# A change to a kernel

A Trainium2 kernel in Tile for eight cores. Each change is traced through the code before it is run; then its result is given, and at the end why.

## The inputs

From the reference program:

~~~python
kernel_name = 'mk_adaln_d1_jaxref_r4_e1c3d7'
~~~

The reference program's inputs, by name, type and shape, before any split over the cores:

~~~text
L0_attn_X: bfloat16 [4, 1024, 512]
L0_attn_Wq: bfloat16 [512, 512]
L0_attn_bq: bfloat16 [512]
L0_attn_Wk: bfloat16 [512, 512]
L0_attn_bk: bfloat16 [512]
L0_attn_Wv: bfloat16 [512, 512]
L0_attn_bv: bfloat16 [512]
L0_attn_Wo: bfloat16 [512, 512]
L0_attn_bo: bfloat16 [512]
L0_ffn_gate_w: bfloat16 [512, 64]
L0_ffn_bias: bfloat16 [64]
L0_ffn_w_gate: bfloat16 [64, 512, 192]
L0_ffn_w_up: bfloat16 [64, 512, 192]
L0_ffn_w_down: bfloat16 [64, 192, 512]
L0_ffn_ws_gate: bfloat16 [512, 192]
L0_ffn_ws_up: bfloat16 [512, 192]
L0_ffn_ws_down: bfloat16 [192, 512]
L0_c: bfloat16 [4, 512]
L0_wmod: bfloat16 [512, 3072]
~~~

## The kernel

This version passes the check below.

~~~python
import numpy as np
import ml_dtypes
from concourse import mybir, bass
F32 = mybir.dt.float32
BF = mybir.dt.bfloat16
F16 = mybir.dt.float16
I32 = mybir.dt.int32
U32 = mybir.dt.uint32
ACT = mybir.ActivationFunctionType
OP = mybir.AluOpType
AX = mybir.AxisListType
GRP = [list(range(8))]
ALL8 = ("core_a", "core_b", "hbm")
def input_shard_spec():
    return {
        "L0_attn_X": (("core_a", "core_b"), None, None),
        "L0_attn_Wq": ("hbm", None),
        "L0_attn_Wk": ("hbm", None),
        "L0_attn_Wv": ("hbm", None),
        "L0_attn_bq": ("hbm",),
        "L0_attn_bk": ("hbm",),
        "L0_attn_bv": ("hbm",),
        "L0_wmod": (None, ALL8),
        "L0_ffn_w_gate": (ALL8, None, None),
        "L0_ffn_w_up": (ALL8, None, None),
        "L0_ffn_w_down": (ALL8, None, None),
    }
def exchange(tc, out, in_, rearrange=None, repeat=None):
    with tc.collective(replica_groups=GRP, shared_outs=[out], sems=1) as cc:
        (recv,) = cc.sems
        n = cc.remote_dma_broadcast_einops(out, in_, remote_sem=recv, rearrange=rearrange, repeat=repeat)
        cc.wait_inc(recv, n, acquire=[out])
def kernel(tc, ins, outs):
    nc = tc.nc
    g = {k.replace("L0_attn_", "").replace("L0_ffn_", "").replace("L0_", ""): v for k, v in ins.items()}
    out = outs[0]
    bfnp = ml_dtypes.bfloat16
    pid = nc.vector.partition_id()
    my_b = pid >> 1
    def const(pool, name, arr, dt, eng=None):
        npdt = {F32: np.float32, BF: bfnp, F16: np.float16}[dt]
        t = nc.inline_tensor(np.ascontiguousarray(arr.astype(npdt)), name="c_" + name)
        s = pool.tile(list(arr.shape), dt, name=name)
        (eng or nc.sync).dma_start(s[:], t[:])
        return s
    import contextlib
    with contextlib.ExitStack() as st:
        keep = st.enter_context(tc.sbuf_pool(name="keep", bufs=1))
        ps = st.enter_context(tc.psum_pool(name="ps", bufs=2))
        dram = st.enter_context(tc.tile_pool(name="dram", bufs=1, space=bass.MemoryType.DRAM))
        def psm():
            return ps.tile([128, 512], F32, name="sm", bufs=3)
        modb = keep.tile([128, 4, 2048], F32, name="modb")
        x_all = keep.tile([128, 8, 512], BF, name="x_all")
        WoT = keep.tile([128, 4, 512], BF, name="WoT")
        o_all = [keep.tile([128, 8, 128], F16, name=f"o_all{h}") for h in range(2)]
        s1 = contextlib.ExitStack()
        p1 = s1.enter_context(tc.sbuf_pool(name="ph1", bufs=1))
        s0 = contextlib.ExitStack()
        p0 = s0.enter_context(tc.sbuf_pool(name="ph0", bufs=1, side="right"))
        w2 = s0.enter_context(tc.sbuf_pool(name="w2", bufs=2, side="right"))
        mh = keep.tile([128, 8], F32, name="mh")
        nc.vector.memset(mh[:], -0.5)
        wz = p0.tile([128, 512], BF, name="wz")
        nc.vector.memset(wz[:], 0.0)
        dmy2 = p0.tile([128, 8], F32, name="dmy2")
        nc.scalar.activation(dmy2[:], mh[:], ACT.Exp)
        c_sb = p0.tile([4, 512], BF, name="c_sb")
        nc.sync.dma_start(c_sb[:], g["c"][:, :])
        qi = np.arange(128)
        NEG = -1e30
        cst = np.concatenate([np.eye(128), np.where(qi[None, :] > qi[:, None], NEG, 0.0), np.where(qi[:, None] > qi[None, :], NEG, 0.0)], axis=1)
        cb3 = const(keep, "cb3", cst, BF)
        ib, mS, mT = cb3[:, 0:128], cb3[:, 128:256], cb3[:, 256:384]
        x_sb = p0.tile([128, 8, 512], BF, name="x_sb")
        xr = g["X"][0].rearrange("(t p) d -> p t d", p=128)
        nc.sync.dma_start(x_sb[:, 0:2], xr[:, 0:2])
        wm = p0.tile([128, 4, 384], BF, name="wm")
        nc.sync.dma_start(wm[:], g["wmod"][:, :].rearrange("(k p) n -> p k n", p=128))
        for q in range(1, 4):
            nc.sync.dma_start(x_sb[:, 2 * q:2 * q + 2], xr[:, 2 * q:2 * q + 2])
        w_sb = {}
        for nm in ("Wk", "Wq", "Wv"):
            w_sb[nm] = p0.tile([128, 2, 512], BF, name=nm + "s")
            nc.sync.dma_start(w_sb[nm][:], g[nm][:, :].rearrange("(o p) d -> p o d", p=128))
        bqk = p0.tile([128, 2, 2], BF, name="bqk")
        with nc.allow_non_contiguous_dma(reason="bias columns"):
            nc.sync.dma_start(bqk[:, 0, :], g["bq"][:].rearrange("(o p) -> p o", p=128))
            nc.sync.dma_start(bqk[:, 1, :], g["bk"][:].rearrange("(o p) -> p o", p=128))
        if_ = keep.tile([128, 128], F32, name="if_")
        ih = keep.tile([128, 128], F16, name="ih")
        nc.gpsimd.tensor_copy(if_[:], ib)
        nc.gpsimd.tensor_copy(ih[:], ib)
        dmy = p0.tile([128, 8], F32, name="dmy")
        nc.gpsimd.memset(dmy[:], 1.0)
        nc.gpsimd.tensor_tensor(dmy[:], dmy[:], mh[:], OP.pow)
        warm = ps.tile([128, 512], F32, name="tr", bufs=1)
        for i in range(14):
            nc.tensor.matmul(warm[:], wz[:, 0:128], wz[:], start=True, stop=True)
        hp = contextlib.ExitStack()
        hp.enter_context(tc.high_priority())
        pt = ps.tile([128, 4, 4], BF, name="sm", bufs=3)
        for i in range(4):
            nc.tensor.transpose(pt[:, i, :], c_sb[:, i * 128:i * 128 + 128], ib[0:4, 0:4])
        cT = p0.tile([128, 16], F32, name="cT")
        nc.vector.tensor_copy(cT[:], pt[:].rearrange("p k b -> p (k b)"))
        e0 = p0.tile([128, 16], F32, name="e0")
        nc.scalar.activation(e0[:], cT[:], ACT.Exp, scale=-1.0)
        nc.vector.tensor_scalar(e0[:], e0[:], 1.0, None, op0=OP.add)
        nc.vector.reciprocal(e0[:], e0[:])
        nc.vector.tensor_tensor(e0[:], e0[:], cT[:], OP.mult)
        sT = p0.tile([128, 2, 16], BF, name="sT")
        nc.vector.tensor_copy(sT[:, 0], e0[:])
        nc.vector.tensor_tensor(sT[:, 1], e0[:], sT[:, 0], OP.subtract)
        pm = psm()
        for j in range(3):
            for i in range(8):
                nc.tensor.matmul(pm[:, j * 4:j * 4 + 4], wm[:, i % 4, j * 128:j * 128 + 128], sT[:, i // 4, (i % 4) * 4:(i % 4) * 4 + 4],
                                 start=i == 0, stop=i == 7, skip_group_check=True)
        mod_mine = p0.tile([128, 12], F32, name="mod_mine")
        nc.vector.tensor_copy(mod_mine[:], pm[:, 0:12])
        modT = p0.tile([128, 8, 12], F32, name="modT")
        exchange(tc, modT[:], mod_mine[:], repeat="R p f -> S p R f")
        mv = modT[:].rearrange("p r f -> p (r f)").rearrange("p (c b) -> p c b", b=4)
        sc1 = p0.tile([128, 8, 5], F32, name="sc1")
        nc.vector.memset(sc1[:], 0.0)
        nc.vector.tensor_copy(sc1[:, :, 0:4], mv[:, 0:8, :])
        scb = p0.tile([128, 8, 1], F32, name="scb")
        nc.vector.tensor_copy(scb[:], sc1[:, :, bass.ds(my_b, 1)])
        nc.vector.tensor_scalar(scb[:, 4:8, :], scb[:, 4:8, :], 1.0, None, op0=OP.add)
        sah = p0.tile([128, 4, 2], BF, name="sah")
        nc.vector.tensor_copy(sah[:, :, 0:1], scb[:, 0:4, :])
        nc.vector.tensor_tensor(sah[:, :, 1:2], scb[:, 0:4, :], sah[:, :, 0:1], OP.subtract)
        mf = keep.tile([128, 4, 4, 4], F32, name="mf")
        t0 = p0.tile([128, 4, 4], F32, name="t0")
        for j, sec in ((0, 2), (3, 5)):
            src = mv[:, sec * 4:sec * 4 + 4, :].rearrange("p k b -> p b k")
            nc.vector.tensor_scalar(t0[:], src, 0.0, 2.0, op0=OP.is_ge, op1=OP.mult)
            nc.vector.tensor_scalar(t0[:], t0[:], -1.0, None, op0=OP.add)
            nc.vector.tensor_tensor(mf[:, j], src, t0[:], OP.mult)
            nc.vector.scalar_tensor_tensor(mf[:, j], mf[:, j], 0.25, t0[:], OP.max, OP.mult)
        nc.vector.tensor_copy(mf[:, 1], mv[:, 12:16, :].rearrange("p k b -> p b k"))
        nc.vector.tensor_scalar(mf[:, 2], mv[:, 16:20, :].rearrange("p k b -> p b k"), 1.0, None, op0=OP.add)
        pf = ps.tile([128, 512], F32, name="tr", bufs=1)
        nc.tensor.transpose(pf[0:64, 0:128], mf[:].rearrange("p s b k -> p (s b k)"), if_[:])
        mfT = p0.tile([64, 128], F32, name="mfT")
        nc.vector.tensor_copy(mfT[:], pf[0:64, 0:128])
        moddram = dram.tile([4, 4, 512], F32, name="moddram")
        nc.sync.dma_start(moddram[:].rearrange("s b f -> (s b f)").rearrange("(r f) -> r f", f=128), mfT[:])
        for j in range(4):
            nc.sync.dma_start(modb[:, :, j * 512:j * 512 + 512], moddram[j:j + 1, :, :].to_broadcast([128, 4, 512]))
        hp.close()
        for i in range(8):
            nc.tensor.matmul(warm[:], x_sb[:, 4, 0:128], x_sb[:, 5, :], start=True, stop=True)
        for i in range(10):
            nc.tensor.matmul(warm[:], x_sb[:, 6, 0:128], x_sb[:, 7, :], start=True, stop=True)
        exchange(tc, x_all[:], x_sb[:], rearrange="R p S f -> S p R f")
        wT = {}
        for nm in ("Wk", "Wq", "Wv"):
            wt = p0.tile([128, 4, 256], BF, name=nm + "T")
            pt = ps.tile([128, 4, 256], BF, name="sm", bufs=3)
            for k in range(4):
                for o in range(2):
                    nc.tensor.transpose(pt[:, k, o * 128:o * 128 + 128], w_sb[nm][:, o, k * 128:k * 128 + 128], ib)
            nc.scalar.copy(wt[:], pt[:])
            wT[nm] = wt
        st6 = p0.tile([128, 8, 6], F32, name="st6")
        mvr = p0.tile([128, 8, 2], F32, name="mvr")
        rstd = p0.tile([128, 8], F32, name="rstd")
        nmr = p0.tile([128, 8], F32, name="nmr")
        hhi = [p0.tile([128, 4, 512], F16, name=f"hhi{n}") for n in range(2)]
        hlo = [p0.tile([128, 4, 512], F16, name=f"hlo{n}") for n in range(2)]
        xn = [p0.tile([128, 512], F32, name="xn", bufs=8) for t in range(8)]
        for n in range(2):
            for t in range(4 * n, 4 * n + 4):
                nc.vector.bn_stats(st6[:, t, :], x_sb[:, t, :])
                nc.vector.bn_aggr(mvr[:, t, :], st6[:, t, :])
            ts = slice(4 * n, 4 * n + 4)
            nc.vector.tensor_scalar(rstd[:, ts], mvr[:, ts, 1], 1e-5, None, op0=OP.add)
            nc.gpsimd.tensor_tensor(rstd[:, ts], rstd[:, ts], mh[:, ts], OP.pow)
            nc.vector.scalar_tensor_tensor(nmr[:, ts], mvr[:, ts, 0], -1.0, rstd[:, ts], OP.mult, OP.mult)
            for t in range(4 * n, 4 * n + 4):
                if t % 2:
                    nc.vector.tensor_scalar(xn[t][:], x_sb[:, t, :], rstd[:, t:t + 1], nmr[:, t:t + 1], op0=OP.mult, op1=OP.add)
                else:
                    nc.scalar.activation(xn[t][:], x_sb[:, t, :], ACT.Identity, scale=rstd[:, t:t + 1], bias=nmr[:, t:t + 1])
            for k in range(4):
                if k % 2 == 0:
                    ptw = ps.tile([128, 2, 512], F32, name="big", bufs=2)
                pt = ptw[:, k % 2, :]
                for t in range(4):
                    nc.tensor.transpose(pt[:, t * 128:t * 128 + 128], xn[4 * n + t][:, k * 128:k * 128 + 128], if_[:])
                nc.scalar.activation(hhi[n][:, k, :], pt, ACT.Identity, scale=scb[:, 4 + k, :])
                nc.vector.scalar_tensor_tensor(hlo[n][:, k, :], pt, scb[:, 4 + k, :], hhi[n][:, k, :], OP.mult, OP.subtract)
        sc = float(32.0 ** -0.25)
        pb = psm()
        for qk, nm in ((0, "Wq"), (1, "Wk")):
            for o in range(2):
                for k in range(4):
                    nc.tensor.matmul(pb[:, (qk * 2 + o) * 2:(qk * 2 + o) * 2 + 2], wT[nm][:, k, o * 128:o * 128 + 128], sah[:, k, :], start=k == 0, stop=k == 3, skip_group_check=True)
        bqs = p0.tile([128, 2, 2], F32, name="bqs")
        nc.vector.tensor_reduce(bqs[:].rearrange("p a b -> p (a b)"), pb[:, 0:8].rearrange("p (a b) -> p a b", b=2), axis=AX.X, op=OP.add)
        nc.vector.tensor_tensor(bqs[:], bqs[:], bqk[:], OP.add)
        nc.vector.tensor_scalar(bqs[:], bqs[:], sc, None, op0=OP.mult)
        sar = p0.tile([128, 4, 2, 128], BF, name="sar")
        for k in range(4):
            nc.gpsimd.tensor_copy(sar[:, k], sah[:, k, :].unsqueeze(2).to_broadcast([128, 2, 128]))
        o_mine = [p1.tile([128, 8, 128], F16, name=f"o_mine{h}") for h in range(2)]
        QS = [p1.tile([97, 4, 1024], F16, name=f"QS{o}") for o in range(2)]
        KS = [p1.tile([97, 4, 1024], F16, name=f"KS{o}") for o in range(2)]
        qn = [p1.tile([128, 1024], F16, name=f"qn{o}") for o in range(2)]
        kn = [p1.tile([128, 1024], F16, name=f"kn{o}") for o in range(2)]
        V = p1.tile([128, 8, 8, 33], F16, name="V")
        ql = [p0.tile([128, 1024], F16, name=f"ql{i}") for i in range(4)]
        one_d = nc.inline_tensor(np.ones((1, 4096), np.float16), name="c_one")
        def proj(o, qk, n):
            nm, nat = (("Wq", qn), ("Wk", kn))[qk]
            pq = psm()
            for i in range(8):
                src = hhi[n] if i < 4 else hlo[n]
                nc.tensor.matmul(pq[:], wT[nm][:, i % 4, o * 128:o * 128 + 128], src[:, i % 4, :], start=i == 0, stop=i == 7)
            sl_ = slice(n * 512, n * 512 + 512)
            nc.scalar.activation(nat[o][:, sl_], pq[:], ACT.Identity, scale=sc, bias=bqs[:, qk, o:o + 1])
            q32 = w2.tile([128, 512], F32, name="q32")
            nc.scalar.activation(q32[:], pq[:], ACT.Identity, scale=sc, bias=bqs[:, qk, o:o + 1])
            nc.gpsimd.tensor_tensor(ql[o * 2 + qk][:, sl_], q32[:], nat[o][:, sl_], OP.subtract)
        def stack(o, qk):
            S, nat = ((QS, qn), (KS, kn))[qk]
            lo = ql[o * 2 + qk]
            dh = dram.tile([128, 1024], F16, name=f"dh{o}{qk}")
            dl = dram.tile([128, 1024], F16, name=f"dl{o}{qk}")
            nc.sync.dma_start(dh[:], nat[o][:])
            nc.sync.dma_start(dl[:], lo[:])
            for j, src in enumerate((dh, dl, dh) if qk == 0 else (dh, dh, dl)):
                nc.sync.dma_start(S[o][j * 32:j * 32 + 32, :, :], src[:].rearrange("(h p) f -> p h f", h=4))
        proj(0, 1, 0)
        proj(0, 0, 0)
        nc.gpsimd.memset(V[:, :, :, 32:33], 1.0)
        patx = contextlib.ExitStack()
        pa_ = patx.enter_context(tc.sbuf_pool(name="pat", bufs=2))
        CHB = [[(0, 512, 512)], [(1, 512, 512)], [(2, 512, 512)], [(3, 512, 512)], [(4, 512, 512)], [(5, 640, 384), (7, 896, 128)]]
        CHA = [[(0, 0, 512)], [(1, 128, 384), (3, 384, 128)], [(2, 256, 256), (6, 768, 256)]]
        def row_max(p, order):
            o, pr = p // 2, p % 2
            for qh in order:
                mx = pa_.tile([128, 2, 4, 2], F32, name=f"mxt{qh}")
                for i in range(4 * qh, 4 * qh + 4):
                    W = 128 * (i + 1)
                    for c0 in range(0, W, 512):
                        w = min(512, W - c0)
                        pp = ps.tile([128, 2, 512], F32, name="big", bufs=2)
                        for h in range(2):
                            r0 = 64 * pr + 32 * h
                            nc.tensor.matmul(pp[:, h, 0:w], qn[o][r0:r0 + 32, i * 128:i * 128 + 128], kn[o][r0:r0 + 32, c0:c0 + w], start=True, stop=True, skip_group_check=True)
                        if c0 + w == W:
                            for h in range(2):
                                nc.tensor.matmul(pp[:, h, w - 128:w], ib, mS, start=False, stop=True, skip_group_check=True)
                        nc.vector.tensor_reduce(mx[:, :, i % 4, c0 // 512], pp[:, :, 0:w], axis=AX.X, op=OP.max)
                        yield 0.07 + 2 * w / 960, mx[0:1, 0, i % 4, c0 // 512:c0 // 512 + 1]
                mneg = pa_.tile([128, 8], F32, name="mneg")
                if qh == 0:
                    nc.vector.tensor_scalar(mneg[:], mx[:].rearrange("p h i c -> p (h i) c")[:, :, 0], -1.0, None, op0=OP.mult)
                else:
                    nc.vector.tensor_reduce(mneg[:], mx[:].rearrange("p h i c -> p (h i) c"), axis=AX.X, op=OP.max, negate=True)
                pp = ps.tile([8, 128], F32, name="tr", bufs=1)
                nc.tensor.transpose(pp[0:8, 0:128], mneg[:], if_[:])
                mr = pa_.tile([8, 128], F16, name="mr")
                nc.scalar.copy(mr[:], pp[0:8, 0:128])
                for h in range(2):
                    nc.scalar.dma_start(QS[o][96:97, 2 * pr + h, qh * 512:qh * 512 + 512], mr[4 * h:4 * h + 4, :])
        def soft(p):
            o, pr = p // 2, p % 2
            PTs = [pa_.tile([128, 9, 512], F16, name="PT", bufs=3) for _ in range(2)]
            loc = {}
            def chunk(hh, gi, grp):
                hd = 2 * pr + hh
                pp = psm()
                c0 = 0
                for j, q0, w in grp:
                    nc.tensor.matmul(pp[:, c0:c0 + w], KS[o][:, hd, j * 128:j * 128 + 128], QS[o][:, hd, q0:q0 + w],
                                     start=c0 == 0, stop=True, skip_group_check=True)
                    if q0 == j * 128:
                        nc.tensor.matmul(pp[:, c0:c0 + 128], ib, mT, start=False, stop=True, skip_group_check=True)
                    for q in range(q0, q0 + w, 128):
                        loc[(j, q // 128)] = (gi, c0 + q - q0)
                    c0 += w
                nc.scalar.activation(PTs[hh][:, gi, :], pp[:], ACT.Exp)
            for hh in range(2):
                for gi, grp in enumerate(CHB):
                    chunk(hh, gi, grp)
                    yield 0.3
            for hh in range(2):
                for gi, grp in enumerate(CHA):
                    chunk(hh, 6 + gi, grp)
                    yield 0.3
            for hh in range(2):
                po = psm()
                for i in range(8):
                    for j in range(i + 1):
                        gi, c0 = loc[(j, i)]
                        nc.tensor.matmul(po[:, i * 33:i * 33 + 33], PTs[hh][:, gi, c0:c0 + 128], V[:, j, p * 2 + hh, :], start=j == 0, stop=j == i, skip_group_check=True)
                    if i % 2:
                        yield (0.1, 0.2, 0.35, 0.45)[i // 2]
                ou = pa_.tile([128, 8, 33], F32, name="ou")
                nc.scalar.copy(ou[:].rearrange("p i d -> p (i d)"), po[:, 0:264])
                rc = pa_.tile([128, 8, 1], F32, name="rc")
                nc.vector.reciprocal(rc[:], ou[:, :, 32:33])
                c0 = pr * 64 + hh * 32
                nc.gpsimd.tensor_tensor(o_mine[o][:, :, c0:c0 + 32], ou[:, :, 0:32], rc[:].to_broadcast([128, 8, 32]), OP.mult)
        loads = []
        def gated(src):
            if loads:
                dst, el, dr = loads.pop(0)
                nc.gpsimd.tensor_copy(el, src)
                nc.gpsimd.dma_start(dst, dr)
        steps = [0]
        def weave(main, fill, alpha):
            budget = 0.0
            for d, src in main:
                steps[0] += 1
                if steps[0] > 26:
                    gated(src)
                budget += d * alpha
                while budget > 0.0:
                    c = next(fill, None)
                    if c is None:
                        return
                    budget -= c
        def vproj():
            pbv = psm()
            for i in range(8):
                nc.tensor.matmul(pbv[:, 0:256], sar[:, i % 4, i // 4, :], wT["Wv"][:, i % 4, :], start=i == 0, stop=i == 7)
            bv2 = p0.tile([128, 256], F32, name="bv2")
            nc.vector.tensor_tensor(bv2[:], pbv[:, 0:256], bv_b[:], OP.add)
            yield 1.0
            for t in range(8):
                pv = psm()
                for k in range(4):
                    nc.tensor.matmul(pv[:, 0:256], hhi[t // 4][:, k, (t % 4) * 128:(t % 4) * 128 + 128], wT["Wv"][:, k, :], start=k == 0, stop=k == 3)
                v32 = w2.tile([128, 256], F32, name="v32")
                nc.scalar.copy(v32[:], pv[:, 0:256])
                nc.gpsimd.tensor_tensor(V[:, t, :, 0:32], v32[:].rearrange("p (h d) -> p h d", h=8),
                                        bv2[:].rearrange("p (h d) -> p h d", h=8), OP.add)
                yield 0.53
        def fill0():
            proj(0, 1, 1)
            yield 0.1
            proj(0, 0, 1)
            yield 3.6
            stack(0, 1)
            stack(0, 0)
            yield from vproj()
            for n in range(2):
                for qk in (1, 0):
                    proj(1, qk, n)
                    yield 2.1
            stack(1, 1)
            stack(1, 0)
        def maxes():
            for p in range(4):
                yield from row_max(p, (0, 1) if p == 0 else (1, 0))
        for o in range(2):
            nc.sync.dma_start(KS[o][96:97, :, :], one_d[:])
        bv_b = p0.tile([128, 256], BF, name="bv_b")
        nc.sync.dma_start(bv_b[:], g["bv"][:].unsqueeze(0).to_broadcast([128, 256]))
        main = maxes()
        weave(main, fill0(), 0.8)
        s0.close()
        pw = st.enter_context(tc.sbuf_pool(name="pw", bufs=1, side="right"))
        wg = pw.tile([128, 8, 4, 192], BF, name="wg")
        wu = pw.tile([128, 8, 4, 192], BF, name="wu")
        wd = pw.tile([96, 8, 2, 512], BF, name="wd")
        sg = pw.tile([128, 4, 192], BF, name="sg")
        su = pw.tile([128, 4, 192], BF, name="su")
        sd = pw.tile([96, 2, 512], BF, name="sd")
        for t, nm in ((wg, "w_gate"), (wu, "w_up")):
            for e in range(8):
                loads.append((t[:, e], t[0:1, e, 0, 0:1], g[nm][e, :, :].rearrange("(p k) f -> p k f", p=128)))
        loads.append((sg[:], sg[0:1, 0, 0:1], g["ws_gate"][:, :].rearrange("(k p) f -> p k f", p=128)))
        loads.append((su[:], su[0:1, 0, 0:1], g["ws_up"][:, :].rearrange("(k p) f -> p k f", p=128)))
        loads.append((sd[:], sd[0:1, 0, 0:1], g["ws_down"][:, :].rearrange("(k p) f -> p k f", p=96)))
        for e in range(8):
            loads.append((wd[:, e], wd[0:1, e, 0, 0:1], g["w_down"][e, :, :].rearrange("(k p) f -> p k f", p=96)))
        ar = np.arange
        rst = np.ones((8, 32)); rst[:, 0] = 0.0
        kbase = 6146.0 - 96.0 * ar(8)[:, None] - 768.0 * ar(8)[None, :]
        ae_e, ae_a = ar(96) % 8, ar(96) // 8
        pad = lambda m: np.concatenate([m, np.zeros((32, m.shape[1]))], axis=0)
        dm_e = pad((ae_e[:, None] == np.tile(ar(8), 8)[None, :]) * 1.0)
        dm_a = pad((ae_a[:, None] == np.repeat(ar(12), 8)[None, :]) * 1.0)
        cf = const(pw, "cf", np.concatenate([np.tile(rst.reshape(1, 256), (128, 1)),
                                             np.tile(kbase.reshape(1, 64), (128, 1)), dm_e, dm_a], axis=1), F32)
        rsts, kbs, dme, dma_ = cf[:, 0:256], cf[:, 256:320], cf[0:96, 320:384], cf[0:96, 384:480]
        cbt = const(pw, "cbt", np.concatenate([np.where(qi[:, None] < qi[None, :], 0.0, -1.0), np.ones((128, 128))], axis=1), BF)
        tri, ones = cbt[:, 0:128], cbt[:, 128:256]
        rowid = np.repeat(ar(32)[None, :] * 128 + qi[:, None] - 2048.0, 8, axis=1)
        eind = pad((ae_e[:, None] == ar(8)[None, :]) * 1.0)
        ch = const(pw, "ch", np.concatenate([rowid, eind], axis=1), F16)
        rowc, eindc = ch[:, 0:256], ch[0:96, 256:264]
        gw = keep.tile([128, 4, 64], BF, name="gw")
        bo_b = keep.tile([128, 512], BF, name="bo_b")
        eb_b = keep.tile([128, 64], BF, name="eb_b")
        wo_sb = patx.enter_context(tc.sbuf_pool(name="pat2", bufs=1)).tile([128, 4, 512], BF, name="wo_sb")
        nc.sync.dma_start(wo_sb[:], g["Wo"][:, :].rearrange("(o p) d -> p o d", p=128))
        nc.sync.dma_start(gw[:], g["gate_w"][:, :].rearrange("(k p) n -> p k n", p=128))
        gwf = keep.tile([128, 4, 64], F32, name="gwf")
        nc.gpsimd.tensor_copy(gwf[:], gw[:])
        nc.sync.dma_start(bo_b[:], g["bo"][:].unsqueeze(0).to_broadcast([128, 512]))
        nc.sync.dma_start(eb_b[:], g["bias"][:].unsqueeze(0).to_broadcast([128, 64]))
        xg = pw.tile([128, 4, 512], F32, name="xg")
        pas = []
        def half_wo():
            for b in range(4):
                if b % 2 == 0:
                    pas.append(ps.tile([128, 2, 512], F32, name="big", bufs=2))
                pt = ps.tile([128, 2, 128], F16, name="sm", bufs=3)
                for k in range(2):
                    nc.tensor.transpose(pt[:, k, :], o_all[0][:, 2 * b + k, :], ih[:])
                oT = pw.tile([128, 2, 128], F16, name=f"oTa{b}")
                nc.vector.tensor_copy(oT[:], pt[:])
                for k in range(2):
                    nc.tensor.matmul(pas[b // 2][:, b % 2, :], oT[:, k, :], WoT[:, 2 * k, :], start=k == 0, stop=False, skip_group_check=True)
                yield 1.0
        def prep_wot():
            for kk in range(2):
                pt = ps.tile([128, 2, 512], BF, name="sm", bufs=3)
                for k in range(2):
                    for o in range(4):
                        nc.tensor.transpose(pt[:, k, o * 128:o * 128 + 128], wo_sb[:, o, (kk * 2 + k) * 128:(kk * 2 + k) * 128 + 128], ib)
                nc.scalar.copy(WoT[:, kk * 2:kk * 2 + 2, :], pt[:])
                yield 0.6
        def fill1():
            yield from soft(0)
            yield from soft(1)
            exchange(tc, o_all[0][:], o_mine[0][:], rearrange="R p S f -> S p R f")
            yield from prep_wot()
            for b in range(4):
                nc.gpsimd.tensor_tensor(xg[:, b, :], bo_b[:], modb[:, b, 0:512], OP.mult)
                nc.gpsimd.tensor_tensor(xg[:, b, :], xg[:, b, :], x_all[:, 2 * b, :], OP.add)
            yield from soft(2)
            yield from half_wo()
            yield from soft(3)
        fill = fill1()
        weave(main, fill, 0.8)
        while loads:
            dst, el, dr = loads.pop(0)
            nc.gpsimd.dma_start(dst, dr)
        for _ in fill:
            pass
        exchange(tc, o_all[1][:], o_mine[1][:], rearrange="R p S f -> S p R f")
        patx.close()
        s1.close()
        p2 = st.enter_context(tc.sbuf_pool(name="ph2", bufs=1, reuse_waits="tile"))
        v2 = st.enter_context(tc.sbuf_pool(name="v2", bufs=2, reuse_waits="tile"))
        Gts = [p2.tile([128, 6, 512], BF, name=f"Gt{i}") for i in range(3)]
        dmy3 = p2.tile([128, 8], F32, name="dmy3")
        nc.scalar.activation(dmy3[:], mh[:], ACT.Sigmoid)
        x1 = xg
        h2T = p2.tile([128, 4, 4, 128], F16, name="h2T")
        st6b = p2.tile([128, 4, 6], F32, name="st6b")
        mv2 = p2.tile([128, 4, 2], F32, name="mv2")
        rs2 = p2.tile([128, 4], F32, name="rs2")
        nm2 = p2.tile([128, 4], F32, name="nm2")
        h2d = dram.tile([4, 8, 128, 512], F16, name="h2d")
        cum = p2.tile([128, 256], F32, name="cum")
        lgp = ps.tile([128, 256], F32, name="tr", bufs=1)
        A = {}
        def s1(b):
            pt = ps.tile([128, 2, 128], F16, name="sm", bufs=3)
            for k in range(2):
                nc.tensor.transpose(pt[:, k, :], o_all[1][:, 2 * b + k, :], ih[:])
            oT = v2.tile([128, 2, 128], F16, name="oT")
            nc.scalar.copy(oT[:], pt[:])
            A["pa", b] = pa = pas[b // 2][:, b % 2, :]
            for k in range(2):
                nc.tensor.matmul(pa, oT[:, k, :], WoT[:, 2 * k + 1, :], start=False, stop=k == 1, skip_group_check=True)
        def s2(b):
            A["xn", b] = x2n = t1 = v2.tile([128, 512], F32, name="x2n", bufs=4)
            nc.vector.tensor_tensor(t1[:], A["pa", b], modb[:, b, 0:512], OP.mult)
            nc.vector.tensor_tensor(x1[:, b, :], t1[:], xg[:, b, :], OP.add)
            nc.vector.bn_stats(st6b[:, b, :], x1[:, b, :])
            nc.vector.bn_aggr(mv2[:, b, :], st6b[:, b, :])
            c = slice(b, b + 1)
            nc.vector.tensor_scalar(rs2[:, c], mv2[:, b, 1:2], 1e-5, None, op0=OP.add)
            nc.gpsimd.tensor_tensor(rs2[:, c], rs2[:, c], mh[:, c], OP.pow)
            nc.vector.scalar_tensor_tensor(nm2[:, c], mv2[:, b, 0:1], -1.0, rs2[:, c], OP.mult, OP.mult)
            nc.scalar.activation(x2n[:], x1[:, b, :], ACT.Identity, scale=rs2[:, c], bias=nm2[:, c])
        def s3(b):
            x2n = A["xn", b]
            pt = ps.tile([128, 4, 128], F32, name="sm", bufs=3)
            for k in range(4):
                nc.tensor.transpose(pt[:, k, :], x2n[:, k * 128:k * 128 + 128], if_[:])
            A["hT", b] = hT = v2.tile([128, 4, 128], F32, name="hT", bufs=4)
            for k in range(4):
                if k == 1:
                    nc.vector.tensor_scalar(hT[:, k, :], pt[:, k, :], mf[:, 2, b, k:k + 1], mf[:, 1, b, k:k + 1], op0=OP.mult, op1=OP.add)
                else:
                    nc.scalar.activation(hT[:, k, :], pt[:, k, :], ACT.Identity, scale=mf[:, 2, b, k:k + 1], bias=mf[:, 1, b, k:k + 1])
            for k in range(4):
                nc.tensor.matmul(lgp[:, b * 64:b * 64 + 64], hT[:, k, :], gwf[:, k, :], start=k == 0, stop=k == 3, skip_group_check=True)
        def s5(b):
            hm = A["xn", b]
            nc.gpsimd.tensor_tensor(hm[:], A["xn", b][:], modb[:, b, 1024:1536], OP.mult)
            h2 = v2.tile([128, 512], F16, name="h2")
            nc.gpsimd.tensor_tensor(h2[:], hm[:], modb[:, b, 512:1024], OP.add)
            exchange(tc, h2d[b], h2[:], repeat="R p f -> S R p f")
        for b in range(4):
            s1(b)
        s2(0)
        s2(1)
        s3(0)
        s2(2)
        s3(1)
        s2(3)
        s5(0)
        s3(2)
        s5(1)
        s3(3)
        s5(2)
        sgm = p2.tile([128, 4, 64], F32, name="sgm")
        nc.scalar.activation(sgm[:], lgp[:].rearrange("p (b e) -> p b e", b=4), ACT.Sigmoid)
        sb_ = p2.tile([128, 4, 64], F32, name="sb_")
        for b in range(4):
            nc.scalar.copy(h2T[:, :, b, :], A["hT", b][:])
        nc.vector.tensor_tensor(sb_[:], sgm[:], eb_b[:].unsqueeze(1).to_broadcast([128, 4, 64]), OP.add)
        gsv = sb_[:].rearrange("p b (g e) -> p (b g) e", e=8)
        H = p2.tile([128, 32, 4], F32, name="hi4")
        L = p2.tile([128, 32, 4], F32, name="lo4")
        nc.vector.tensor_tensor(H[:], gsv[:, :, 0:4], gsv[:, :, 4:8], OP.max)
        nc.vector.tensor_tensor(L[:], gsv[:, :, 0:4], gsv[:, :, 4:8], OP.min)
        n = 4
        while n > 1:
            n //= 2
            H2 = p2.tile([128, 32, n], F32, name=f"H{n}")
            L2 = p2.tile([128, 32, n], F32, name=f"L{n}")
            M2 = p2.tile([128, 32, n], F32, name=f"M{n}")
            nc.vector.tensor_tensor(M2[:], H[:, :, 0:n], H[:, :, n:2 * n], OP.min)
            nc.vector.tensor_tensor(L2[:], L[:, :, 0:n], L[:, :, n:2 * n], OP.max)
            nc.vector.tensor_tensor(H2[:], H[:, :, 0:n], H[:, :, n:2 * n], OP.max)
            nc.vector.tensor_tensor(L2[:], L2[:], M2[:], OP.max)
            H, L = H2, L2
        gsc = p2.tile([128, 4, 8], F32, name="gsc")
        nc.vector.tensor_tensor(gsc[:], H[:].rearrange("p (b g) o -> p b (g o)", b=4), L[:].rearrange("p (b g) o -> p b (g o)", b=4), OP.add)
        g8 = p2.tile([128, 4, 8], F32, name="g8")
        pen = p2.tile([128, 4, 8], F32, name="pen")
        for b in range(4):
            nc.vector.max(g8[:, b, :], gsc[:, b, :])
        nc.vector.tensor_tensor(pen[:], gsc[:], g8[:, :, 3:4].to_broadcast([128, 4, 8]), OP.is_lt)
        tmp = p2.tile([128, 4, 64], F32, name="tmp")
        nc.vector.scalar_tensor_tensor(tmp[:].rearrange("p b (g e) -> p (b g) e", e=8), pen[:].rearrange("p b g -> p (b g)").unsqueeze(2).to_broadcast([128, 32, 8]),
                                       -1e30, gsv, OP.mult, OP.add)
        t8 = p2.tile([128, 4, 8], F32, name="t8")
        for b in range(4):
            nc.vector.max(t8[:, b, :], tmp[:, b, :])
        selS = p2.tile([128, 8, 8, 4], BF, name="selS")
        selv = selS[:].rearrange("p g e b -> p b g e")
        for b in range(4):
            nc.vector.tensor_scalar(selv[:, b], tmp[:, b, :].rearrange("p (g e) -> p g e", e=8), t8[:, b, 5:6], None, op0=OP.is_ge)
        selR = p2.tile([128, 8, 8, 4], BF, name="selR")
        exchange(tc, selR[:].rearrange("p c e b -> p c (e b)"), selS[:].rearrange("p g e b -> p g (e b)"), rearrange="R p S f -> S p R f")
        s5(3)
        v_e = lambda t: t.rearrange("p (e b c) -> p e b c", e=8, b=4)
        v_s = lambda t: t.rearrange("p (b m) -> p b m", b=4)
        mv_ = selR[:].rearrange("p c e b -> p e b c")
        ms_ = selR[:].rearrange("p c e b -> p b (c e)")
        hp = contextlib.ExitStack()
        hp.enter_context(tc.high_priority())
        pp = ps.tile([128, 2, 512], F32, name="big", bufs=2)
        nc.tensor.matmul(v_e(pp[:, 1, 0:256]), ones, mv_, start=True, stop=True, skip_group_check=True)
        nc.tensor.matmul(v_s(pp[:, 0, 0:256]), tri, ms_, start=True, stop=True, skip_group_check=True)
        nc.vector.tensor_tensor_scan(cum[:], rsts, pp[:, 1, 0:256], 0.0, OP.mult, OP.add)
        pos = p2.tile([128, 256], F32, name="pos")
        nc.vector.tensor_tensor(pos[:].rearrange("p (t e) -> p t e", e=8), cum[:].rearrange("p (e t) -> p t e", e=8), pp[:, 0, 0:256].rearrange("p (t e) -> p t e", e=8), OP.add)
        val = p2.tile([128, 256], F32, name="val")
        nc.vector.scalar_tensor_tensor(v_s(val[:]), v_s(pos[:]), 96.0, ms_, OP.is_lt, OP.mult)
        pv1 = p2.tile([128, 256], F32, name="pv1")
        nc.vector.scalar_tensor_tensor(pv1[:], pos[:], 1.0, val[:], OP.add, OP.mult)
        code = p2.tile([128, 8, 8, 4], F32, name="code")
        nc.scalar.copy(code[:].rearrange("p c e b -> p b (c e)"), v_s(pv1[:]))
        codeR = p2.tile([128, 8, 8, 4], F32, name="codeR")
        exchange(tc, codeR[:].rearrange("p c e b -> p c (e b)"), code[:].rearrange("p c e b -> p c (e b)"), rearrange="R p S f -> S p R f")
        posi = p2.tile([128, 256], I32, name="posi")
        nc.vector.tensor_scalar(posi[:], pv1[:], -1.0, None, op0=OP.add)
        bmi = p2.tile([128, 256], I32, name="bmi")
        nc.vector.tensor_scalar(bmi[:], posi[:], 7, None, op0=OP.bitwise_and)
        bh = p2.tile([128, 256], F16, name="bh")
        nc.vector.tensor_copy(bh[:], bmi[:])
        ah = p2.tile([128, 256], F16, name="ah")
        nc.vector.tensor_tensor(ah[:], posi[:], bmi[:], OP.subtract)
        oA = p2.tile([128, 32, 12, 8], F16, name="oA")
        oB = p2.tile([128, 32, 8, 8], F16, name="oB")
        v_t = lambda t: t.rearrange("p (t e) -> p t e", e=8)
        for a in range(12):
            nc.vector.tensor_scalar(oA[:, :, a, :], v_t(ah[:]), 8.0 * a, None, op0=OP.is_equal)
        for j in range(8):
            nc.vector.scalar_tensor_tensor(oB[:, :, j, :], v_t(bh[:]), float(j), v_t(rowc), OP.is_equal, OP.mult)
        px = psm()
        for t in range(32):
            nc.tensor.matmul(px[0:96, 0:64], oA[:, t].rearrange("p a e -> p (a e)"), oB[:, t].rearrange("p j e -> p (j e)"), start=t == 0, stop=t == 31)
        pr = p2.tile([96, 8, 8], F32, name="pr")
        nc.vector.tensor_tensor(pr[:].rearrange("p j e -> p (j e)"), px[0:96, 0:64], dme, OP.mult)
        slot = p2.tile([96, 8], F32, name="slot")
        nc.vector.tensor_reduce(slot[:], pr[:], axis=AX.X, op=OP.add)
        D = p2.tile([96, 12, 8], F16, name="D")
        nc.vector.tensor_tensor(D[:], slot[:].unsqueeze(1).to_broadcast([96, 12, 8]), dma_.rearrange("p (a j) -> p a j", j=8), OP.mult)
        pi = psm()
        nc.tensor.matmul(pi[0:96, 0:8], D[:].rearrange("p a j -> p (a j)"), eindc, start=True, stop=True)
        idx = p2.tile([96, 8], U32, name="idx")
        nc.vector.tensor_scalar(idx[:], pi[0:96, 0:8], 2048.0, None, op0=OP.add)
        hp.close()
        for b in range(4):
            nc.vector.tensor_tensor(sgm[:, b, :].rearrange("p (g e) -> p g e", e=8), sgm[:, b, :].rearrange("p (g e) -> p g e", e=8), selv[:, b], OP.mult)
        smm = p2.tile([128, 4], F32, name="smm")
        nc.vector.tensor_reduce(smm[:], sgm[:], axis=AX.X, op=OP.add)
        nc.vector.reciprocal(smm[:], smm[:])
        nc.vector.tensor_scalar(smm[:], smm[:], 2.5, None, op0=OP.mult)
        sa_ = p2.tile([96, 2, 512], BF, name="sa_")
        for f in range(2):
            pgs = ps.tile([128, 1024], F32, name="big", bufs=2)
            for u in range(2):
                w = sg if u == 0 else su
                for k in range(4):
                    nc.tensor.matmul(pgs[0:96, u * 512:u * 512 + 512], w[:, k, f * 96:f * 96 + 96], h2T[:, k].rearrange("p b t -> p (b t)"), start=k == 0, stop=k == 3)
            ss = v2.tile([128, 512], F32, name="x2n", bufs=4)[0:96, :]
            nc.scalar.activation(ss[:], pgs[0:96, 0:512], ACT.Sigmoid)
            nc.vector.tensor_tensor(ss[:], ss[:], pgs[0:96, 0:512], OP.mult)
            nc.vector.tensor_tensor(sa_[:, f, :], ss[:], pgs[0:96, 512:1024], OP.mult)
        h2rows = h2d[:].rearrange("b r p f -> (b r p) f")
        Yd = dram.tile([8, 8, 96, 512], BF, name="Yd")
        B = {}
        def g0(e):
            xb = v2.tile([96, 512], F16, name="xb", bufs=4)
            nc.gpsimd.indirect_dma_start(out=xb[:], out_offset=None, in_=h2rows, in_offset=bass.IndirectOffsetOnAxis(ap=idx[:, e:e + 1], axis=0), compute_op=OP.bypass)
            pt = ps.tile([128, 4, 128], F16, name="tr", bufs=1)
            for k in range(4):
                nc.tensor.transpose(pt[:, k, 0:96], xb[:].rearrange("s (p k) -> s k p", k=4)[:, k, :], ih[0:96, 0:96])
            XT = v2.tile([128, 4, 96], F16, name="XT")
            nc.vector.tensor_copy(XT[:], pt[:, :, 0:96])
            B["XT", e] = XT
        def g1(e):
            XT = B["XT", e]
            B["pg", e] = pg = ps.tile([96, 4, 96], F32, name="big", bufs=2)
            for f in range(4):
                w = wg if f < 2 else wu
                for k in range(4):
                    nc.tensor.matmul(pg[:, f, :], w[:, e, k, (f % 2) * 96:(f % 2) * 96 + 96], XT[:, k, :], start=k == 0, stop=k == 3, skip_group_check=True)
        def g2(e):
            pg = B["pg", e]
            sl = v2.tile([96, 2, 96], F32, name="sl")
            nc.scalar.activation(sl[:], pg[:, 0:2, :], ACT.Sigmoid)
            nc.vector.tensor_tensor(sl[:], sl[:], pg[:, 0:2, :], OP.mult)
            ae = v2.tile([96, 2, 96], BF, name="ae")
            nc.vector.tensor_tensor(ae[:], sl[:], pg[:, 2:4, :], OP.mult)
            py = psm()
            for f in range(2):
                nc.tensor.matmul(py[0:96, :], ae[:, f, :], wd[:, e, f, :], start=f == 0, stop=f == 1)
            Y = v2.tile([96, 512], BF, name="Y", bufs=4)
            nc.scalar.copy(Y[:], py[0:96, :])
            B["n", e] = cc.remote_dma_broadcast_einops(Yd[e], Y[:], remote_sem=cc.sems[e], repeat="R p f -> S R p f")
        with tc.collective(replica_groups=GRP, shared_outs=[Yd[q] for q in range(8)], sems=8) as cc:
            g0(0)
            for e in range(8):
                if e < 7:
                    g0(e + 1)
                g1(e)
                if e:
                    g2(e - 1)
            g2(7)
            for q in range(8):
                cc.wait_inc(cc.sems[q], B["n", q], acquire=[Yd[q]])
        crv = codeR[:].rearrange("p d e b -> p d (e b)")
        pos_c = val[:].rearrange("p (d m) -> p d m", d=8)
        nc.vector.tensor_scalar(pos_c, crv, 0.5, None, op0=OP.is_gt)
        key = pos[:].rearrange("p (d m) -> p d m", d=8)
        nc.vector.scalar_tensor_tensor(key.rearrange("p d (e b) -> p (d e) b", b=4), crv.rearrange("p d (e b) -> p (d e) b", b=4), -1.0,
                                       kbs.unsqueeze(2).to_broadcast([128, 64, 4]), OP.mult, OP.add)
        kk_ = tmp
        nc.vector.tensor_tensor(kk_[:].rearrange("p b m -> p m b"), key.rearrange("p d (e b) -> p (d e) b", b=4),
                                pos_c.rearrange("p d (e b) -> p (d e) b", b=4), OP.mult)
        k8 = p2.tile([128, 4, 8], F32, name="k8")
        for b in range(4):
            nc.vector.max(k8[:, b, :], kk_[:, b, :])
        kidx = p2.tile([128, 4, 8], U32, name="kidx")
        k8c = p2.tile([128, 4, 8], F32, name="k8c")
        nc.vector.tensor_scalar(k8c[:], k8[:], 2.0, -1.0, op0=OP.max, op1=OP.mult)
        nc.vector.tensor_scalar(kidx[:], k8c[:], 6145.0, None, op0=OP.add)
        eq = p2.tile([128, 6, 64], F32, name="eq")
        wk = p2.tile([128, 4, 6], F32, name="wk")
        for b in range(4):
            nc.vector.tensor_tensor(eq[:], kk_[:, b, :].unsqueeze(1).to_broadcast([128, 6, 64]), k8[:, b, 0:6].unsqueeze(2).to_broadcast([128, 6, 64]), OP.is_equal)
            nc.vector.tensor_tensor(eq[:], eq[:], sgm[:, b, :].unsqueeze(1).to_broadcast([128, 6, 64]), OP.mult)
            nc.vector.tensor_reduce(wk[:, b, :], eq[:], axis=AX.X, op=OP.add)
        nc.vector.scalar_tensor_tensor(wk[:], k8[:, :, 0:6], 0.5, wk[:], OP.is_gt, OP.mult)
        nc.vector.tensor_tensor(wk[:], wk[:], smm[:].unsqueeze(2).to_broadcast([128, 4, 6]), OP.mult)
        Yrows = Yd[:].rearrange("e r p f -> (e r p) f")
        oalls = [x_all[:]] + [t[:].rearrange("p e k f -> p (e k f)")[:, 0:4096].rearrange("p (r f) -> p r f", r=8) for t in (wg, wu)] + [v2.tile([128, 8, 512], BF, name="oall", bufs=1)[:]]
        C = {}
        def c1(b):
            C["dg", b] = dg = v2.tile([128, 6, 128], BF, name="dg")
            for k in range(6):
                nc.scalar.activation(dg[:, k, :], ib, ACT.Copy, scale=wk[:, b, k:k + 1])
            C["Gt", b] = Gt = Gts[b % 3]
            for k in range(6):
                nc.gpsimd.indirect_dma_start(out=Gt[:, k, :], out_offset=None, in_=Yrows, in_offset=bass.IndirectOffsetOnAxis(ap=kidx[:, b, k:k + 1], axis=0), compute_op=OP.bypass)
        def c2(b):
            dg, Gt = C["dg", b], C["Gt", b]
            po = psm()
            for f in range(2):
                nc.tensor.matmul(po[:], sa_[:, f, b * 128:b * 128 + 128], sd[:, f, :], start=f == 0, stop=False)
            for k in range(6):
                nc.tensor.matmul(po[:], dg[:, k, :], Gt[:, k, :], start=False, stop=k == 5)
            t2 = v2.tile([128, 512], F32, name="x2n", bufs=4)
            nc.vector.tensor_tensor(t2[:], po[:], modb[:, b, 1536:2048], OP.mult)
            om = v2.tile([128, 512], BF, name="om")
            nc.vector.tensor_tensor(om[:], t2[:], x1[:, b, :], OP.add)
            C["n", b] = cc.remote_dma_broadcast_einops(oalls[b], om[:], remote_sem=cc.sems[b], repeat="R p f -> S p R f")
        def c3(b):
            cc.wait_inc(cc.sems[b], C["n", b], acquire=[oalls[b]])
            nc.sync.dma_start(out[b].rearrange("(r p) f -> p r f", p=128), oalls[b])
        with tc.collective(replica_groups=GRP, shared_outs=oalls, sems=4) as cc:
            c1(0)
            c1(1)
            c2(0)
            c1(2)
            c2(1)
            c3(0)
            c1(3)
            c2(2)
            c3(1)
            c2(3)
            c3(2)
            c3(3)
~~~

## The check

Each version is built for the chip and then run in the instruction-level simulator with its race detector on. The run must end, and the outputs must be finite and agree with the reference within bounds. A version can fail by a data race, a semaphore race, a deadlock, NaN or inf, wrong values, a read of memory that it has not written, or a refusal by the build. The simulator fills memory that was never written with NaN and refuses most reads of bytes that still belong to an earlier tile. Tile gives a tile its slot at its first write; tiles of one tag take their slots in the order in which the code first writes them, while other ready work may be reordered; a deadlock over slots is found when the kernel is built.

## Change 1, to the kernel above

~~~diff
--- before.py
+++ after.py
@@ -25,6 +25,7 @@
         "L0_ffn_w_up": (ALL8, None, None),
         "L0_ffn_w_down": (ALL8, None, None),
     }
+from concourse.libnrt import CoreAddress, get_dma_mask_from_physical, logical_to_physical_core_id
 def exchange(tc, out, in_, rearrange=None, repeat=None):
     with tc.collective(replica_groups=GRP, shared_outs=[out], sems=1) as cc:
         (recv,) = cc.sems
@@ -713,9 +714,15 @@
             nc.vector.tensor_tensor(t2[:], po[:], modb[:, b, 1536:2048], OP.mult)
             om = v2.tile([128, 512], BF, name="om")
             nc.vector.tensor_tensor(om[:], t2[:], x1[:, b, :], OP.add)
-            C["n", b] = cc.remote_dma_broadcast_einops(oalls[b], om[:], remote_sem=cc.sems[b], repeat="R p f -> S p R f")
+            for arm in tc.SwitchCoreId([mybir.EngineType.Pool]):
+                r = arm.logical % 8
+                to0 = lambda q: logical_to_physical_core_id(arm.logical - r, arm.node_id_4) if q < 0 else get_dma_mask_from_physical(
+                    logical_to_physical_core_id(arm.logical - r + q, arm.node_id_4), to0(-1))
+                dst = CoreAddress.from_physical(to0(-1))
+                cc.remote_dma(oalls[b][:, r, :], om[:], remote_sem=cc.sems[b], pid=dst.pnc, routing_id=dst.rid, dma_engine_mask=to0(r))
+                if r == 0:
+                    cc.wait_inc(cc.sems[b], sum(to0(q).bit_count() for q in range(8)), acquire=[oalls[b]])
         def c3(b):
-            cc.wait_inc(cc.sems[b], C["n", b], acquire=[oalls[b]])
             nc.sync.dma_start(out[b].rearrange("(r p) f -> p r f", p=128), oalls[b])
         with tc.collective(replica_groups=GRP, shared_outs=oalls, sems=4) as cc:
             c1(0)
~~~

### Trace

1. The diff, in order.
   - Hunk 1 adds three imported names: `CoreAddress`, `get_dma_mask_from_physical`, `logical_to_physical_core_id`. No memory is touched.
   - Hunk 2, in `c2`, removes the broadcast of `om` into `oalls[b]` and adds a Pool `tc.SwitchCoreId` with one `cc.remote_dma` per arm. It touches slice `oalls[b][:, r, :]`, tag `om` (two slots) and `cc.sems[b]`.
   - Hunk 2 also moves `cc.wait_inc(..., acquire=[oalls[b]])` out of `c3` and under `if r == 0`. The output DMA in `c3` is unchanged.

2. Names and addresses. `to0(-1)` evaluates `logical_to_physical_core_id(arm.logical - r, ...)`, which is core 0 of the group. `to0(q)` for q ≥ 0 is the DMA mask from core q to core 0. For arm 5, r = 5, the destination is core 0, the slice is `[:, 5, :]` and the mask is `to0(5)`. The lambda is used inside its own arm, so `r` and `arm` are still that arm's values. The indices are sound.

3. Shapes. `om` is [128, 512] BF and `oalls[b][:, r, :]` is [128, 512] BF. Arms 0 to 7 fill rows 0 to 7 on core 0, with no overlap. Both ends are SBUF, which is legal for a DMA.

4. Semaphore count on core 0. Does the wait match the arrivals? It expects `sum(to0(q).bit_count() for q in range(8))`, one per engine in each sender's mask. The Trainium skill, in its DMA page, says that each participating engine's last descriptor posts a +1 after its data. Eight senders with those masks would meet that sum exactly. How `remote_dma` itself counts is not shown. Each b has its own semaphore, so no other b can satisfy the wait.

5. Can the earlier wait hang? The calls are c1(0), c1(1), c2(0), c1(2), c2(1), c3(0), c1(3), c2(2), c3(1), c2(3), c3(2), c3(3). Core 0's Pool now stops in c2(0) before the gathers of c1(2). It needs cores 1 to 7 to reach c2(0). Those cores have no `wait_inc` there, and their gathers read their local `Yd`, already acquired at the end of the preceding collective. No core waits on core 0's later work, so there is no cycle. For b = 3 the argument is the same.

6. Core 0's read. The wait acquires `oalls[b]`, and the `nc.sync.dma_start(out[b]..., oalls[b])` follows it in the code, so the read depends on the acquire. Rows 0 to 7 have all landed. Core 0's output looks right.

7. Cores 1 to 7. Who writes `oalls[b]` there? Every arm names core 0 as its destination. An arm with r = 1 sends row 1 to core 0 and writes nothing locally. The old broadcast, `repeat="R p f -> S p R f"`, was the only writer on these cores, and its wait is gone with it. Yet `c3` has no core condition: all eight cores run the output DMA.

8. What that DMA reads on cores 1 to 7, by b:
   - b = 0: `x_all`, still the gathered X from the first exchange. Written, but not the result.
   - b = 1 and b = 2: the first 4096 elements per partition of `wg` and `wu`, whose full row is 8·4·192 = 6144. These hold expert weights loaded by `loads`.
   - b = 3: `v2.tile([128, 8, 512], BF, name="oall", bufs=1)`, 8192 bytes per partition. Its only writer was the removed broadcast.

9. Does `shared_outs=oalls` write `oall`? It declares the destinations of the collective; no printed line moves bytes into `oall` on cores 1 to 7. `v2` opens after `patx.close()` and `s1.close()`, on space that phase-one pools may have held. The bytes are therefore never written or still an earlier tile's. In c3(3) the DMA reads all 128 × 8 × 512 of them.

10. Neighbours. `om` has two slots and is reused at b = 2; the remote send reads it as the broadcast did, and its source release is not shown. The race on `x_all`, `wg` and `wu` at cores 1 to 7 closes, since no remote write reaches them in this collective.

11. Weighing. On every schedule cores 1 to 7 read `oall` with no writer, which stops the run before outputs are compared. Stale `out[0]` to `out[2]` on those cores would follow as wrong values if those copies are compared. The doubt is whether the simulator lets a plain copy of such bytes pass and only core 0's output counts; then the version would stand. The forecast is a refused read of unwritten memory at c3(3).

Verdict before the run: it reads memory that it has not written, or goes out of bounds (chance of passing: 27 in 100).

### Result

The version read memory that it had not written, or went out of bounds.

~~~text
concourse.bass_interp.WorkerFailure: Worker process crashed during simulation: 2 (exit code 1), 3 (exit code 1), 4 (exit code 1), 5 (exit code 1), 6 (exit code 1), 7 (exit code 1), 8 (exit code 1)
Worker 2 raised RuntimeError: Attempt to read data for sbuf tensor oall_2474 (id: 264) accessed memory that's potentially conflicting with
- wz_120 (line 65, id: 12)
- dmy2_122 (line 67, id: 13)
- c_sb_124 (line 69, id: 14)
- x_sb_128 (line 76, 
~~~

## Trying a fix

Steps 7 to 9 found this fault. The printed message has worker 2 reading `oall_2474` (id 264) over bytes conflicting with `wz_120`, `dmy2_122` and `c_sb_124`; its list is cut after `x_sb_128`. Workers 2 to 8 crashed, likely cores 1 to 7. `c3` must read only on core 0.

~~~diff
--- before.py
+++ after.py
@@ -724,5 +724,7 @@
                     cc.wait_inc(cc.sems[b], sum(to0(q).bit_count() for q in range(8)), acquire=[oalls[b]])
         def c3(b):
-            nc.sync.dma_start(out[b].rearrange("(r p) f -> p r f", p=128), oalls[b])
+            for arm in tc.SwitchCoreId([mybir.EngineType.Pool]):
+                if arm.logical % 8 == 0:
+                    nc.gpsimd.dma_start(out[b].rearrange("(r p) f -> p r f", p=128), oalls[b])
         with tc.collective(replica_groups=GRP, shared_outs=oalls, sems=4) as cc:
             c1(0)
~~~

Only core 0, the destination of all eight sends, now reads `oalls[b]`, after the count announced in `c2`. Peers need nothing that follows this wait on core 0, so no cycle forms, and no tile is added. Seven of every eight arms are empty, which the build may dislike. The larger risk is that `out` on cores 1 to 7 stays unwritten: if the check compares those copies, it fails. Chance of passing: 62 in 100.

The patched version passed the check.

The patch cures the fault: core 0 alone reads `oalls[b]`, and the pass shows that the check does not need `out` on cores 1 to 7. The patched version was not run on a chip. "`c3` must read only on core 0" is too strong for the refusal, which concerns b = 3 alone. Given up: the output DMA moves from `nc.sync` to Pool, where core 0's gathers of `c1(3)` can queue behind the one of `c3(0)`.

## Why change 1 failed

The rule is the check's own: most reads of bytes that still belong to an earlier tile are refused, and this one was. Before the change the broadcast protected the read in `c3(3)`: it filled `oall` on all eight cores, and every core waited for its own count. As called here, `cc.wait_inc` only declares a coming count; it writes nothing.

By the code a chip (not run) would only copy stale bytes to the `out` of cores 1 to 7, which the patched version leaves unwritten; core 0's `oalls[b]` is filled by the same sends in both.

The trace in hindsight. Steps 7 and 9 decided it. Step 5 is false: "Core 0's Pool now stops in c2(0)". The wait is only a declaration; in the failing version Pool goes on to the gathers, and on core 0 the later read of `oalls[b]` waits. The other arms announce nothing, and the join pads them up to core 0's count, so a read after it on cores 1 to 7 is not left hanging.

Step 7's "was the only writer on these cores" holds for `oall` alone; `x_all`, `wg` and `wu` have earlier writers, as step 8 says. Step 8 is wrong in a detail: the first exchange in the code fills `modT`, and the second fills `x_all`. Step 4 inferred one increment per engine from the DMA page and left open how `remote_dma` counts; the patched version runs the same count, so its total is reached in the simulator. Step 10 says that "The race on `x_all`, `wg` and `wu`" closes, but the kernel before the change passed with the race detector on, so no such race had been reported.

The doubt in step 11 is settled in two halves. The plain copy is refused, and the `out` of cores 1 to 7, which the patched version does not write, does not fail the check.

To carry over. When a broadcast to all cores becomes a send to one, check every reader of the destination buffer that still runs on the other cores, and whether each such buffer has any local write before that read.
